# A change to a kernel

A Trainium2 kernel in raw Bass. Each change is traced through the code before it is run; then its result is given, and at the end why.

## The inputs

The reference program's inputs, by name, type and shape:

~~~text
L0_attn_x: float32 [32, 512, 256]
L0_attn_decay_logit: float32 [256]
L0_attn_W: float32 [256, 256]
L0_attn_b: float32 [256]
L0_attn_conv_w: float32 [256, 1, 5]
L0_attn_conv_b: float32 [256]
L0_ffn_Wp1: float32 [256, 128]
L0_ffn_bp1: float32 [128]
L0_ffn_Wp2: float32 [128, 8]
L0_ffn_bp2: float32 [8]
L0_ffn_W1: float32 [8, 256, 512]
L0_ffn_b1: float32 [8, 512]
L0_ffn_W2: float32 [8, 512, 256]
L0_ffn_b2: float32 [8, 256]
L0_ffn_Wo: float32 [256, 256]
L0_ffn_bo: float32 [256]
L0_c: float32 [32, 256]
L0_wmod: float32 [256, 1536]
~~~

## The kernel

This version passes the check below. Parts that the changes do not touch are left out, as marked.

~~~python
import concourse.bass as bass
from concourse import mybir
from contextlib import ExitStack
def adaln_attention_ffn_kernel(nc, x, decay_logit, W, b, conv_w, conv_b, Wp1, bp1, Wp2, bp2,
                               W1, b1, W2, b2, Wo, bo, c_in, wmod, out):
    f32 = mybir.dt.float32
    f32r = mybir.dt.float32r
    u32 = mybir.dt.uint32
    ALU = mybir.AluOpType
    ACT = mybir.ActivationFunctionType
    P = 128
    B, T, D = x.shape
    E, _, F = W1.shape
    NAV = Wp1.shape[1]
    TAPS = conv_w.shape[2]
    PAD = (TAPS - 1) // 2
    TT = T // P
    DC = D // P
# ... lines 19 to 30 stand in the diff
    def tok(dram):
        return dram.rearrange("(t p) d -> p t d", p=P)
    with ExitStack() as ctx:
        def sb(name, shape, dt=f32):
            return ctx.enter_context(nc.sbuf_tensor(name, shape, dt))
        def bank(name):
            return ctx.enter_context(nc.psum_tensor(name, [P, 512], f32))
# ... lines 38 to 43 stand in the diff
        fresh = sb("fresh", [P, DC])
        w_nat = sb("w_nat", [P, DC, D])
        mixT = sb("mixT", [P, DC, D])
        taps = sb("taps", [P, DC, TAPS])
        bias_b = sb("bias_b", [P, DC])
        bias_c = sb("bias_c", [P, DC])
        bias_bc = sb("bias_bc", [P, DC])
        wp1 = sb("wp1", [P, DC, NAV])
        bp1_sb = sb("bp1_sb", [P, 1])
        wp2 = sb("wp2", [P, E])
        bp2_sb = sb("bp2_sb", [1, E])
        wo = sb("wo", [P, DC, D])
        b1_all = sb("b1_all", [P, E, FC])
        b2_all = sb("b2_all", [P, DC, E])
        bo_all = sb("bo_all", [E, D])
        c_nat = sb("c_nat", [B, D])
        silu_cT = sb("silu_cT", [P, DC, B])
        wmod_sb = sb("wmod_sb", [P, DC, 6 * D])
        mods = sb("mods", [P, B, MODS])
        gate_raw = sb("gate_raw", [P, DC, B])
        gate_sign = sb("gate_sign", [P, DC, B])
        gate_size = sb("gate_size", [P, DC, B])
        gate = sb("gate", [P, DC, B])
        gb_raw = sb("gb_raw", [B, D])
        gb_sign = sb("gb_sign", [B, D])
        gb_size = sb("gb_size", [B, D])
        gb_rows = sb("gb_rows", [B, D])
# ... lines 71 to 79 stand in the diff
        x_sb = sb("x_sb", [P, 2, TT, D])
        modc = sb("modc", [P, 2, MODS])
        st1 = sb("st1", [P, TT, 6])
        mv1 = sb("mv1", [P, TT, 2])
        ve1 = sb("ve1", [P, TT])
        rstd1 = sb("rstd1", [P, TT])
        mr1 = sb("mr1", [P, TT])
        nmr1 = sb("nmr1", [P, TT])
        xn1 = sb("xn1", [P, TT, D])
        h = sb("h", [P, DC, T + 2 * PAD])
        S = sb("S", [P, DC, T])
        r1T = sb("r1T", [P, DC, T])
        x1 = sb("x1", [P, 2, TT, D])
        st2 = sb("st2", [P, TT, 6])
        mv2 = sb("mv2", [P, TT, 2])
        ve2 = sb("ve2", [P, TT])
        rstd2 = sb("rstd2", [P, TT])
# ... lines 97 to 111 stand in the diff
        TR = [bank("TR0"), bank("TR1")]
        U = [bank("U0"), bank("U1")]
        Q = [bank("Q0"), bank("Q1")]
        s_setup = sem("s_setup")
        s_wmod = sem("s_wmod")
        s_w2 = [sem("s_w2a"), sem("s_w2b")]
        s_pool_const = sem("s_pool_const")
        s_pe_setup = sem("s_pe_setup")
# ... lines 120 to 133 stand in the diff
        stats1_ready = sem("stats1_ready")
        pool_rstd1 = sem("pool_rstd1")
        norm1_ready = sem("norm1_ready")
        xn1_ready = sem("xn1_ready")
        t1_done = sem("t1_done")
        h_ready = sem("h_ready")
        S_ready = sem("S_ready")
        mix_done = sem("mix_done")
        conv_step = sem("conv_step")
        conv_done = sem("conv_done")
        r1_ready = sem("r1_ready")
        t2_done = sem("t2_done")
        x1_ready = sem("x1_ready")
        dve_st2 = sem("dve_st2")
        stats2_ready = sem("stats2_ready")
        pool_rstd2 = sem("pool_rstd2")
        norm2_ready = sem("norm2_ready")
        xn2_ready = sem("xn2_ready")
        t3_done = sem("t3_done")
        hid_ready = sem("hid_ready")
        r_nav = sem("r_nav")
        nav_ready = sem("nav_ready")
        r_logits = sem("r_logits")
# ... lines 157 to 176 stand in the diff
                slot(2 * m + 1, m, 1)
            for i in range(B - 4, B + 1):
                slot(i, i // 2, i % 2)
        def inside(i, off):
            return not isinstance(i, int) or 0 <= i + off < B
        block = ctx.enter_context(nc.Block())
        @block.sync
        def _(sp):
            def load_x(i, half, par):
                wait(sp, x1_ready, 2 * (i - 1))
                sp.dma_start(x_sb[:, par], tok(x[bass.ds(i, 1)].rearrange("o t d -> (o t) d"))).then_inc(x_loaded[par], 16)
            load_x(0, 0, 0)
            load_x(1, 0, 1)
            small = [(decay[:, :], decay_logit.rearrange("(c p) -> p c", p=P)),
# ... lines 191 to 193 left out
                     (bias_b[:, :], b.rearrange("(c p) -> p c", p=P)),
                     (bias_c[:, :], conv_b.rearrange("(c p) -> p c", p=P)),
                     (wp1[:, :, :], Wp1.rearrange("(c p) n -> p c n", p=P)),
                     (bp1_sb[:, :], bp1.rearrange("(p o) -> p o", o=1)),
                     (wp2[:, :], Wp2),
                     (bp2_sb[:, :], bp2.rearrange("(o e) -> o e", o=1)),
                     (wo[:, :, :], Wo.rearrange("(c p) d -> p c d", p=P)),
                     (bo_all[:, :], bo.rearrange("(o d) -> o d", o=1).to_broadcast([E, D]))]
            with nc.allow_non_contiguous_dma(reason="small vectors onto partitions"):
                for dst, src in small:
                    sp.dma_start(dst, src).then_inc(s_setup, 16)
                for e in range(E):
                    sp.dma_start(b1_all[:, e, :], b1[e].rearrange("(c p) -> p c", p=P)).then_inc(s_setup, 16)
# ... lines 207 to 226 stand in the diff
                    sp.wait_ge(s_setup, SETUP_LOADED)
# ... lines 228 to 236 stand in the diff
                if inside(i, -1):
                    for k in range(HB):
                        sp.wait_ge(o_ready, HB * (i - 1) + k + 1)
                        ts = slice(k * TPB, (k + 1) * TPB)
                        sp.dma_start(tok(out[bass.ds(i - 1, 1)].rearrange("o t d -> (o t) d"))[:, ts], o_sb[:, 1 - par, ts]).then_inc(stored[1 - par], 16)
                if inside(i, 3) and inside(i, 1):
                    load_x(i + 3, half + 1, 1 - par)
            slots(sp, slot)
            for q in stored:
                sp.wait_ge(q, 16 * HB * B // 2)
        @block.gpsimd
        def _(pool):
            nc.gpsimd.memset(ident[:, :], 0.0).then_inc(s_pool_const, 1)
            nc.gpsimd.memset(eps_t[:, :], EPS).then_inc(s_pool_const, 1)
            nc.gpsimd.memset(minus_half[:, :], -0.5).then_inc(s_pool_const, 1)
            nc.gpsimd.memset(minus_one[:, :], -1.0).then_inc(s_pool_const, 1)
            nc.gpsimd.memset(ones_r[:, :].bitcast(f32), 1.0).then_inc(s_pool_const, 1)
            nc.gpsimd.memset(beta_w[:, :, :].bitcast(f32), 0.0).then_inc(s_pool_const, 1)
            nc.gpsimd.memset(h[:, :, :], 0.0).then_inc(s_pool_const, 1)
            pool.wait_ge(s_pool_const, 7)
            nc.gpsimd.affine_select(out=ident[:, :], in_=ident[:, :], compare_op=ALU.not_equal, fill=1.0,
                                    base=0, pattern=[[-1, P]], channel_multiplier=1).then_inc(s_pool_const, 1)
            def norm_scale(b_, stats_ready, consumed, mv, ve, rstd, mr, nmr, steps, ready):
                pool.wait_ge(stats_ready, b_ + 1)
                wait(pool, consumed, TT * b_)
                nc.gpsimd.tensor_tensor(ve[:, :], mv[:, :, 1], eps_t[:, :], ALU.add).then_inc(steps, 1)
                pool.wait_ge(steps, 3 * b_ + 1)
                nc.gpsimd.tensor_tensor(rstd[:, :], ve[:, :], minus_half[:, :], ALU.pow).then_inc(steps, 1)
                pool.wait_ge(steps, 3 * b_ + 2)
                nc.gpsimd.tensor_tensor(mr[:, :], mv[:, :, 0], rstd[:, :], ALU.mult).then_inc(steps, 1)
# ... lines 267 to 276 stand in the diff
            act.wait_ge(s_setup, SETUP_LOADED)
            nc.scalar.activation(keep[:, :], decay[:, :], ACT.Sigmoid).then_inc(s_act_setup, 1)
            act.wait_ge(s_pe_setup, 1)
            for c in range(DC):
                nc.scalar.activation(silu_cT[:, c], Y[0][:, c * B:(c + 1) * B], ACT.Silu).then_inc(s_act_setup, 1)
            act.wait_ge(s_dve_setup, 1)
            act.wait_ge(s_pe_setup, 2)
# ... lines 284 to 300 stand in the diff
                for j in range(TT):
                    nc.scalar.activation(dst[:, j], src[:, j], ACT.Identity, bias=nmr[:, j:j + 1],
# ... lines 303 to 308 stand in the diff
                if inside(i, 1):
                    wait(act, t2_done, HB * (i + 1))
                    for c in range(DC):
                        act.wait_ge(conv_done, DC * (i + 1) + c + 1)
# ... lines 313 to 342 stand in the diff
            step = [0]
            def done(ins):
                ins.then_inc(s_dve_setup, 1)
                step[0] += 1
                return step[0]
            dve.wait_ge(s_act_setup, 1)
            done(nc.vector.tensor_scalar(fresh[:, :], keep[:, :], -1.0, 1.0, ALU.mult, ALU.add))
            dve.wait_ge(s_setup, SETUP_LOADED)
            n = done(nc.vector.tensor_tensor(bias_bc[:, :], bias_b[:, :], bias_c[:, :], ALU.add))
            dve.wait_ge(s_pe_setup, 3)
            view = TR[0][:, 0:5 * DC * B].rearrange("p (g c r) -> p g c r", g=5, c=DC)
            m4 = mods[:, :, :].rearrange("p r (g c) -> p g c r", c=DC)
            done(nc.vector.tensor_copy(m4[:, SA // DC], view[:, 0]))
            done(nc.vector.tensor_scalar_add(m4[:, CA // DC], view[:, 1], 1.0))
            done(nc.vector.tensor_copy(m4[:, SB // DC], view[:, 3]))
            done(nc.vector.tensor_scalar_add(m4[:, CB // DC], view[:, 4], 1.0))
            n = done(nc.vector.tensor_copy(gate_raw[:, :, :], view[:, 2]))
            dve.wait_ge(s_dve_setup, n)
            done(nc.vector.tensor_scalar(gate_sign[:, :, :], gate_raw[:, :, :], 0.0, 2.0, ALU.is_ge, ALU.mult))
            n = done(nc.vector.scalar_tensor_tensor(out=gate_size[:, :, :], in0=gate_raw[:, :, :], scalar=-1.0, in1=gate_raw[:, :, :], op0=ALU.mult, op1=ALU.max))
            dve.wait_ge(s_dve_setup, n)
            n = done(nc.vector.tensor_scalar_max(gate_size[:, :, :], gate_size[:, :, :], GATE_MIN))
            dve.wait_ge(s_dve_setup, n)
            n = done(nc.vector.scalar_tensor_tensor(out=gate[:, :, :], in0=gate_sign[:, :, :], scalar=-1.0,
                                                    in1=gate_size[:, :, :], op0=ALU.add, op1=ALU.mult))
            dve.wait_ge(s_pe_setup, 4)
            n = done(nc.vector.tensor_copy(gb_raw[:, :], TR[1][0:B, 0:D]))
            dve.wait_ge(s_dve_setup, n)
            done(nc.vector.tensor_scalar(gb_sign[:, :], gb_raw[:, :], 0.0, 2.0, ALU.is_ge, ALU.mult))
            n = done(nc.vector.scalar_tensor_tensor(out=gb_size[:, :], in0=gb_raw[:, :], scalar=-1.0, in1=gb_raw[:, :], op0=ALU.mult, op1=ALU.max))
            dve.wait_ge(s_dve_setup, n)
            n = done(nc.vector.tensor_scalar_max(gb_size[:, :], gb_size[:, :], GATE_MIN))
            dve.wait_ge(s_dve_setup, n)
            n = done(nc.vector.scalar_tensor_tensor(out=gb_rows[:, :], in0=gb_sign[:, :], scalar=-1.0,
                                                    in1=gb_size[:, :], op0=ALU.add, op1=ALU.mult))
            assert n == GATES_DONE
            for c in range(DC):
                done(nc.vector.tensor_copy(mods[:, :, GA + c], gate[:, c, :]))
                n = done(nc.vector.tensor_scalar(mods[:, :, GAB + c], gate[:, c, :], bias_bc[:, c:c + 1], None, ALU.mult))
            dve.wait_ge(s_pe_setup, 5)
            n = done(nc.vector.tensor_tensor(beta[:, :], U[0][0:E, 0:D], bo_all[:, :], ALU.add))
            dve.wait_ge(s_dve_setup, n)
            n = done(nc.vector.tensor_scalar_mul(beta3[:, :], beta[:, :], OUT_SCALE))
            dve.wait_ge(s_dve_setup, n)
            n = done(nc.vector.tensor_copy(beta_parts[:, 0, :], beta3[:, :]))
            dve.wait_ge(s_dve_setup, n)
# ... lines 389 to 399 stand in the diff
                        if k == 0:
                            dve.wait_ge(mix_done, DC * b_ + c + 1)
                        else:
                            dve.wait_ge(conv_step, (TAPS - 1) * DC * b_ + DC * (k - 1) + c + 1)
                        ins = nc.vector.scalar_tensor_tensor(out=Y[c][:, :], in0=h[:, c, k:k + T], scalar=taps[:, c, k:k + 1],
                                                             in1=Y[c][:, :], op0=ALU.mult, op1=ALU.add)
                        ins.then_inc(conv_step if k < TAPS - 1 else conv_done, 1)
            def router(b_, par):
                dve.wait_ge(r_logits, b_ + 1)
                nc.vector.tensor_tensor(logits[:, :], TR[0][0:1, 8:8 + E], bp2_sb[:, :], ALU.add).then_inc(dve_router, 1)
                count = snapped(dve, 2 * b_ + 1)
                dve.wait_ge(s_pool_const, 8)
                dve.wait_ge(dve_router, count)
                nc.vector.max(top8[:, :], logits[:, :]).then_inc(dve_router, 1)
                count = snapped(dve, 2 * b_ + 2)
                dve.wait_ge(s_pool_const, 8)
                dve.wait_ge(dve_router, count)
                nc.vector.max_index(sel8[:, par], top8[:, :], logits[:, :]).then_inc(sel_ready, 1)
            def residual2(b_, half, par):
                for k in range(HB):
                    ts = slice(k * TPB, (k + 1) * TPB)
                    if k == 0:
                        dve.wait_ge(gb_loaded[par], 16 * (half + 1))
                        wait(dve, stored[par], 16 * HB * half)
                    dve.wait_ge(down_done, HB * b_ + k + 1)
                    nc.vector.tensor_tensor(o_sb[:, par, ts], Q[k][:, :].rearrange("p (t d) -> p t d", d=D),
                                            gb_bc[:, par:par + 1].to_broadcast([P, TPB, D]), ALU.mult).then_inc(scaled, 1)
                    dve.wait_ge(scaled, HB * b_ + k + 1)
                    nc.vector.tensor_tensor(o_sb[:, par, ts], o_sb[:, par, ts], x1[:, par, ts], ALU.add).then_inc(o_ready, 1)
            def stats1(b_, half, par):
                wait(dve, hid_ready, DC * (b_ - 1))
                nc.vector.tensor_copy(modc[:, par:par + 1, :], mods[:, bass.ds(b_, 1), :]).then_inc(modc_ready, 1)
                dve.wait_ge(x_loaded[par], 16 * (half + 1))
                for j in range(TT):
                    nc.vector.bn_stats(st1[:, j], x_sb[:, par, j]).then_inc(dve_st1, 1)
                used, full = snapped(dve, b_), snapped(dve, TT * (b_ + 1))
                dve.wait_ge(s_pool_const, 8)
                wait(dve, norm1_ready, used)
                dve.wait_ge(dve_st1, full)
                for j in range(TT):
                    ins = nc.vector.bn_aggr(mv1[:, j], st1[:, j])
                ins.then_inc(stats1_ready, 1)
            def residual1(b_, par):
                wait(dve, o_ready, HB * (b_ - 1))
                for k in range(HB):
                    ts = slice(k * TPB, (k + 1) * TPB)
                    dve.wait_ge(t2_done, HB * b_ + k + 1)
                    nc.vector.tensor_tensor(x1[:, par, ts], x_sb[:, par, ts], TR[k][:, :].rearrange("p (t d) -> p t d", d=D),
                                            ALU.add).then_inc(x1_ready, 1)
                for j in range(TT):
                    dve.wait_ge(x1_ready, HB * b_ + j // TPB + 1)
                    nc.vector.bn_stats(st2[:, j], x1[:, par, j]).then_inc(dve_st2, 1)
                used, full = snapped(dve, b_), snapped(dve, TT * (b_ + 1))
                dve.wait_ge(s_pool_const, 8)
                wait(dve, norm2_ready, used)
                dve.wait_ge(dve_st2, full)
                for j in range(TT):
                    ins = nc.vector.bn_aggr(mv2[:, j], st2[:, j])
                ins.then_inc(stats2_ready, 1)
            def scan(b_):
                wait(dve, mix_done, DC * b_)
                for c in range(DC):
                    dve.wait_ge(h_ready, DC * b_ + c + 1)
                    nc.vector.tensor_tensor_scan(S[:, c], keep[:, c:c + 1].to_broadcast([P, T]), h[:, c, PAD:PAD + T],
# ... lines 464 to 481 stand in the diff
            mm = nc.tensor.matmul
            pe.wait_ge(s_pool_const, 8)
            pe.wait_ge(s_setup, SETUP_LOADED)
            for c in range(DC):
                ins = nc.tensor.transpose(Y[0][:, c * B:(c + 1) * B], c_nat[:, c * P:(c + 1) * P], ident[0:B, 0:B])
            ins.then_inc(s_pe_setup, 1)
            for d in range(DC):
                for e in range(DC):
                    ins = nc.tensor.transpose(Y[1][:, d * D + e * P:d * D + (e + 1) * P], w_nat[:, e, d * P:(d + 1) * P], ident[:, :])
            ins.then_inc(s_pe_setup, 1)
            pe.wait_ge(s_act_setup, 1 + DC)
            pe.wait_ge(s_wmod, 16)
            for g in range(5):
                for d in range(DC):
                    col = (g * DC + d) * B
                    for c in range(DC):
                        ins = mm(TR[0][:, col:col + B], wmod_sb[:, c, g * D + d * P:g * D + (d + 1) * P], silu_cT[:, c],
                                 start=(c == 0), stop=(c == DC - 1))
            ins.then_inc(s_pe_setup, 1)
            for c in range(DC):
                ins = mm(TR[1][0:B, 0:D], silu_cT[:, c], wmod_sb[:, c, 5 * D:6 * D], start=(c == 0), stop=(c == DC - 1))
            ins.then_inc(s_pe_setup, 1)
            for c in range(DC):
# ... lines 505 to 528 stand in the diff
                    tj = slice(j * P, (j + 1) * P)
# ... lines 530 to 561 stand in the diff
                    for k in range(HB):
                        for t in range(TPB):
                            j = k * TPB + t
                            for c in range(DC):
                                ins = nc.tensor.transpose(TR[k][:, t * D + c * P:t * D + (c + 1) * P],
                                                          r1T[:, c, j * P:(j + 1) * P], ident[:, :])
                        ins.then_inc(t2_done, 1)
                if inside(i, 2):
# ... lines 570 to 589 stand in the diff
_INS = ['L0_attn_x', 'L0_attn_decay_logit', 'L0_attn_W', 'L0_attn_b', 'L0_attn_conv_w', 'L0_attn_conv_b',
        'L0_ffn_Wp1', 'L0_ffn_bp1', 'L0_ffn_Wp2', 'L0_ffn_bp2', 'L0_ffn_W1', 'L0_ffn_b1', 'L0_ffn_W2', 'L0_ffn_b2',
        'L0_ffn_Wo', 'L0_ffn_bo', 'L0_c', 'L0_wmod']
_OUTS = [((32, 512, 256), 'float32')]
def kernel(**inputs):
    import numpy as _np
    import concourse.bacc as _bacc
    from concourse import mybir as _mybir
    from concourse.bass_utils import run_bass_kernel_spmd as _run
    nc = _bacc.Bacc("TRN2", target_bir_lowering=False, num_devices=1)
    arrays, args = {}, []
    for name in _INS:
        a = _np.ascontiguousarray(inputs[name])
        arrays[f"in_{name}_dram"] = a
        args.append(nc.dram_tensor(f"in_{name}_dram", a.shape, _mybir.dt.from_np(a.dtype), kind="ExternalInput").ap())
    for i, (shape, dtype) in enumerate(_OUTS):
        dt = _mybir.dt.from_np(_np.dtype(dtype))
        args.append(nc.dram_tensor(f"out_{i}_dram", shape, dt, kind="ExternalOutput").ap())
    adaln_attention_ffn_kernel(nc, *args)
    r = _run(nc, [arrays], core_ids=[0])
    got = tuple(r.results[0][f"out_{i}_dram"] for i in range(len(_OUTS)))
    return got[0]
~~~

## The check

Each version is built for the chip and then run in the instruction-level simulator with its race detector on. The run must end, and the outputs must be finite and agree with the reference within bounds. A version can fail by a data race, a semaphore race, a deadlock, NaN or inf, wrong values, a read of memory that it has not written, or a refusal by the build. The simulator fills memory that was never written with NaN and refuses most reads of bytes that still belong to an earlier tile.

## Change 1, to the kernel above

~~~diff
--- before.py
+++ after.py
@@ -19,12 +19,16 @@
     FC = F // P
     TPB = 512 // D
     HB = TT // TPB
+    GP = 2
     EPS = 1e-5
     OUT_SCALE = 0.3
     GATE_MIN = 0.25
     CA, SA, GA, GAB, CB, SB = (DC * n for n in range(6))
     MODS = 6 * DC
-    PACK = FC * D + FC
+    UP = DC * F
+    DOWN = FC * D
+    PACK = 2 * DOWN + FC
+    up_table = nc.dram_tensor("up_table", (E, P, 2 * UP), f32, kind="Internal").ap()
     down_table = nc.dram_tensor("down_table", (E, P, PACK), f32, kind="Internal").ap()
     beta_table = nc.dram_tensor("beta_table", (E, 2, D), f32, kind="Internal").ap()
     gate_table = nc.dram_tensor("gate_table", (B, D), f32, kind="Internal").ap()
@@ -38,6 +42,7 @@
         def sem(name):
             return ctx.enter_context(nc.semaphore(name))
         ident = sb("ident", [P, P])
+        ident_r = sb("ident_r", [P, P], f32r)
         ones_r = sb("ones_r", [P, P], f32r)
         decay = sb("decay", [P, DC])
         keep = sb("keep", [P, DC])
@@ -71,9 +76,9 @@
         beta = sb("beta", [E, D])
         beta3 = sb("beta3", [E, D])
         beta_parts = sb("beta_parts", [E, 2, D], f32r)
+        w1_nat = sb("w1_nat", [P, 2, UP])
         w2_nat = sb("w2_nat", [P, 2, FC, D])
-        w2T = sb("w2T", [P, 2, DC, F])
-        pack = sb("pack", [P, 2, PACK])
+        w2T = sb("w2T", [P, DC, F])
         eps_t = sb("eps_t", [P, TT])
         minus_half = sb("minus_half", [P, TT])
         minus_one = sb("minus_one", [P, TT])
@@ -97,15 +102,19 @@
         mr2 = sb("mr2", [P, TT])
         nmr2 = sb("nmr2", [P, TT])
         xn2 = sb("xn2", [P, TT, D])
-        hid = sb("hid", [P, 2, DC, T])
+        hid = sb("hid", [P, DC, T])
+        hid_hi = sb("hid_hi", [P, 2, DC, T], f32r)
+        hid_lo = sb("hid_lo", [P, 2, DC, T], f32r)
         nav = sb("nav", [P, 1])
         logits = sb("logits", [1, E])
         top8 = sb("top8", [1, 8])
         sel8 = sb("sel8", [1, 2, 8], u32)
-        up_w = sb("up_w", [P, 2, DC, F])
-        down_w = sb("down_w", [P, 2, PACK])
+        up_w = sb("up_w", [P, 2, 2 * UP], f32r)
+        down_w = sb("down_w", [P, 2, PACK], f32r)
         beta_w = sb("beta_w", [P, 2, D], f32r)
-        hg = sb("hg", [P, FC, T])
+        g = sb("g", [P, FC, T])
+        g_hi = sb("g_hi", [P, FC, T], f32r)
+        g_lo = sb("g_lo", [P, FC, T], f32r)
         gb_bc = sb("gb_bc", [P, 2, D])
         o_sb = sb("o_sb", [P, 2, TT, D])
         Y = [bank("Y0"), bank("Y1")]
@@ -120,14 +129,20 @@
         s_act_setup = sem("s_act_setup")
         s_dve_setup = sem("s_dve_setup")
         s_tables = sem("s_tables")
+        s_w1 = [sem("s_w1a"), sem("s_w1b")]
+        s_ident_r = sem("s_ident_r")
         s_w2T_mm = sem("s_w2T_mm")
         s_w2T_cp = sem("s_w2T_cp")
         s_comb = sem("s_comb")
-        s_pack = sem("s_pack")
-        s_packed_out = [sem("s_packed_a"), sem("s_packed_b")]
+        s_up_hi = sem("s_up_hi")
+        s_up_lo = sem("s_up_lo")
+        s_down_hi = sem("s_down_hi")
+        s_down_lo = sem("s_down_lo")
+        s_saved = [sem("s_saved0"), sem("s_saved1")]
         x_loaded = [sem("x_loaded0"), sem("x_loaded1")]
         gb_loaded = [sem("gb_loaded0"), sem("gb_loaded1")]
-        w_loaded = [sem("w_loaded0"), sem("w_loaded1")]
+        up_loaded = [sem("up_loaded0"), sem("up_loaded1")]
+        down_loaded = [sem("down_loaded0"), sem("down_loaded1")]
         stored = [sem("stored0"), sem("stored1")]
         modc_ready = sem("modc_ready")
         dve_st1 = sem("dve_st1")
@@ -157,20 +172,29 @@
         dve_router = sem("dve_router")
         sel_ready = sem("sel_ready")
         up_done = sem("up_done")
-        gelu_ready = sem("gelu_ready")
+        gelu_out = sem("gelu_out")
+        g_hi_ready = sem("g_hi_ready")
+        g_lo_ready = sem("g_lo_ready")
+        g_lo_dve = sem("g_lo_dve")
+        hid_hi_ready = sem("hid_hi_ready")
+        hid_lo_ready = sem("hid_lo_ready")
         down_done = sem("down_done")
         scaled = sem("scaled")
         o_ready = sem("o_ready")
         SETUP_LOADED = 16 * (12 + E + DC)
         GATES_DONE = 16
         SETUP_STEPS = GATES_DONE + 2 * DC + 4
+        EXPERTS_AT = {(-3, "start"): (0, 1, 2), (-2, "middle"): (3,), (-2, "end"): (4,),
+                      (-1, "start"): (5,), (-1, "middle"): (6,), (-1, "end"): (7,)}
+        def experts_at(i, place):
+            return EXPERTS_AT.get((i, place), ()) if isinstance(i, int) else ()
         def wait(eng, s, v):
             if not isinstance(v, int) or v > 0:
                 eng.wait_ge(s, v)
         def snapped(eng, v):
             return v if isinstance(v, int) else eng.snap(eng.to_reg(v), min_val=0, max_val=4096)
         def slots(eng, slot):
-            for i in range(-2, 4):
+            for i in range(-3, 4):
                 slot(i, i // 2, i % 2)
             with eng.Fori(2, B // 2 - 2) as m:
                 slot(2 * m, m, 0)
@@ -207,20 +231,27 @@
                 for c in range(DC):
                     sp.dma_start(b2_all[:, c, :], b2[:, c * P:(c + 1) * P].rearrange("e p -> p e")).then_inc(s_setup, 16)
             sp.dma_start(wmod_sb[:, :, :], wmod.rearrange("(c p) n -> p c n", p=P)).then_inc(s_wmod, 16)
-            for e in range(E):
-                wait(sp, s_w2T_mm, e - 1)
-                sp.dma_start(w2_nat[:, e % 2], W2[e].rearrange("(c p) d -> p c d", p=P)).then_inc(s_w2[e % 2], 16)
+            for e in range(E + 1):
+                if e < E:
+                    wait(sp, s_w2T_mm, e - 1)
+                    sp.dma_start(w2_nat[:, e % 2], W2[e].rearrange("(c p) d -> p c d", p=P)).then_inc(s_w2[e % 2], 16)
+                    wait(sp, s_up_lo, e - 1)
+                    sp.dma_start(w1_nat[:, e % 2].rearrange("p (c f) -> p c f", c=DC),
+                                 W1[e].rearrange("(c p) f -> p c f", p=P)).then_inc(s_w1[e % 2], 16)
                 if e >= 1:
-                    wait(sp, s_pack, e * 2)
-                    sp.dma_start(down_table[e - 1], pack[:, (e - 1) % 2]).then_inc(s_packed_out[(e - 1) % 2], 16)
-            wait(sp, s_pack, E * 2)
-            sp.dma_start(down_table[E - 1], pack[:, (E - 1) % 2]).then_inc(s_packed_out[(E - 1) % 2], 16)
+                    q = (e - 1) % 2
+                    sp.wait_ge(s_up_lo, e)
+                    sp.dma_start(up_table[e - 1], up_w[:, q].bitcast(f32)).then_inc(s_saved[q], 16)
+                    sp.wait_ge(s_down_lo, 2 * e)
+                    sp.dma_start(down_table[e - 1, :, 0:2 * DOWN], down_w[:, q, 0:2 * DOWN].bitcast(f32)).then_inc(s_saved[q], 16)
+            with nc.allow_non_contiguous_dma(reason="up biases behind the down weights"):
+                sp.dma_start(down_table[:, :, 2 * DOWN:PACK].rearrange("e p f -> p e f"), b1_all[:, :, :]).then_inc(s_tables, 16)
             sp.wait_ge(s_dve_setup, SETUP_STEPS)
             sp.dma_start(gate_table, gb_rows[:, :]).then_inc(s_tables, 16)
             sp.dma_start(beta_table, beta_parts[:, :, :].bitcast(f32)).then_inc(s_tables, 16)
-            sp.wait_ge(s_tables, 32)
-            for q in s_packed_out:
-                sp.wait_ge(q, 16 * E // 2)
+            sp.wait_ge(s_tables, 48)
+            for q in s_saved:
+                sp.wait_ge(q, 16 * E)
             def slot(i, half, par):
                 if inside(i, 0):
                     used, chosen = snapped(sp, HB * (i - 1)), snapped(sp, i + 1)
@@ -228,9 +259,9 @@
                     wait(sp, down_done, used)
                     sp.wait_ge(sel_ready, chosen)
                     e = sp.value_load(sel8[0:1, par, 0:1], min_val=0, max_val=E - 1)
-                    sp.dma_start(up_w[:, par], W1[bass.ds(e, 1)].rearrange("o (c p) f -> p (o c) f", p=P)).then_inc(w_loaded[par], 16)
-                    sp.dma_start(down_w[:, par], down_table[bass.ds(e, 1)].rearrange("o p n -> p (o n)")).then_inc(w_loaded[par], 16)
-                    sp.dma_start(beta_w[0:2, par].bitcast(f32), beta_table[bass.ds(e, 1)].rearrange("o k d -> (o k) d")).then_inc(w_loaded[par], 16)
+                    sp.dma_start(up_w[:, par].bitcast(f32), up_table[bass.ds(e, 1)].rearrange("o p n -> p (o n)")).then_inc(up_loaded[par], 16)
+                    sp.dma_start(down_w[:, par].bitcast(f32), down_table[bass.ds(e, 1)].rearrange("o p n -> p (o n)")).then_inc(down_loaded[par], 16)
+                    sp.dma_start(beta_w[0:2, par].bitcast(f32), beta_table[bass.ds(e, 1)].rearrange("o k d -> (o k) d")).then_inc(down_loaded[par], 16)
                 if inside(i, 1):
                     wait(sp, scaled, HB * i)
                     sp.dma_start(gb_bc[:, 1 - par], gate_table[bass.ds(i + 1, 1)].to_broadcast([P, D])).then_inc(gb_loaded[1 - par], 16)
@@ -267,10 +298,27 @@
                 pool.wait_ge(steps, 3 * b_ + 3)
                 nc.gpsimd.tensor_tensor(nmr[:, :], mr[:, :], minus_one[:, :], ALU.mult).then_inc(ready, 1)
             def slot(i, half, par):
-                if inside(i, 2):
-                    norm_scale(i + 2, stats1_ready, xn1_ready, mv1, ve1, rstd1, mr1, nmr1, pool_rstd1, norm1_ready)
+                opp = 1 - par
+                if inside(i, 0):
+                    wait(pool, down_done, HB * (i - 1))
+                    for c in range(DC):
+                        pool.wait_ge(hid_hi_ready, DC * i + c + 1)
+                        nc.gpsimd.tensor_tensor(hid_lo[:, par, c], hid[:, c], hid_hi[:, par, c].bitcast(f32),
+                                                ALU.subtract).then_inc(hid_lo_ready, 1)
+                def g_low(f):
+                    pool.wait_ge(g_hi_ready, FC * i + f + 1)
+                    nc.gpsimd.tensor_tensor(g_lo[:, f], g[:, f], g_hi[:, f].bitcast(f32), ALU.subtract).then_inc(g_lo_ready, 1)
+                if inside(i, 0):
+                    wait(pool, down_done, HB * i)
+                    for f in range(GP // 2):
+                        g_low(f)
                 if inside(i, 1):
                     norm_scale(i + 1, stats2_ready, xn2_ready, mv2, ve2, rstd2, mr2, nmr2, pool_rstd2, norm2_ready)
+                if inside(i, 0):
+                    for f in range(GP // 2, GP):
+                        g_low(f)
+                if inside(i, 3):
+                    norm_scale(i + 3, stats1_ready, xn1_ready, mv1, ve1, rstd1, mr1, nmr1, pool_rstd1, norm1_ready)
             slots(pool, slot)
         @block.scalar
         def _(act):
@@ -284,17 +332,14 @@
             for c in range(DC):
                 nc.scalar.activation(mixT[:, c], Y[1][:, c * D:(c + 1) * D], ACT.Copy,
                                      scale=fresh[:, c:c + 1]).then_inc(s_act_setup, 1)
-            for e in range(E):
+            def expert(e):
+                act.wait_ge(s_w1[e % 2], 16 * (e // 2 + 1))
+                wait(act, s_saved[e % 2], 32 * (e // 2))
+                nc.scalar.copy(up_w[:, e % 2, 0:UP], w1_nat[:, e % 2]).then_inc(s_up_hi, 1)
                 for k in range(2):
                     act.wait_ge(s_comb, 2 * e + k + 1)
-                    if e >= 2 and k == 0:
-                        act.wait_ge(s_packed_out[e % 2], 16 * (e // 2))
-                    n = FC // 2 * D
-                    ins = nc.scalar.activation(pack[:, e % 2, k * n:(k + 1) * n], Q[k][:, :], ACT.Copy, scale=OUT_SCALE)
-                    if k == 0:
-                        ins.then_inc(s_pack, 1)
-                    else:
-                        nc.scalar.copy(pack[:, e % 2, FC * D:], b1_all[:, e, :]).then_inc(s_pack, 1)
+                    nc.scalar.activation(down_w[:, e % 2, k * DOWN // 2:(k + 1) * DOWN // 2], Q[k][:, :], ACT.Copy,
+                                         scale=OUT_SCALE).then_inc(s_down_hi, 1)
             def normalise(b_, src, dst, rstd, nmr, scale_ready, used, ready):
                 act.wait_ge(scale_ready, b_ + 1)
                 wait(act, used, DC * b_)
@@ -303,6 +348,8 @@
                                          scale=rstd[:, j:j + 1]).then_inc(ready, 1)
             def slot(i, half, par):
                 opp = 1 - par
+                for e in experts_at(i, "start"):
+                    expert(e)
                 if inside(i, 0):
                     act.wait_ge(r_nav, i + 1)
                     nc.scalar.activation(nav[:, :], TR[0][:, 0:1], ACT.Gelu, bias=bp1_sb[:, 0:1]).then_inc(nav_ready, 1)
@@ -313,30 +360,44 @@
                         nc.scalar.activation(r1T[:, c], Y[c][:, :], ACT.Identity, bias=modc[:, opp, GAB + c:GAB + c + 1],
                                              scale=modc[:, opp, GA + c:GA + c + 1]).then_inc(r1_ready, 1)
                 if inside(i, 2):
-                    normalise(i + 2, x_sb[:, par], xn1, rstd1, nmr1, norm1_ready, t1_done, xn1_ready)
                     wait(act, conv_done, DC * (i + 2))
                     act.wait_ge(modc_ready, i + 3)
                     for c in range(DC):
                         act.wait_ge(t1_done, DC * (i + 2) + c + 1)
                         nc.scalar.activation(h[:, c, PAD:PAD + T], Y[c][:, :], ACT.Identity, bias=modc[:, par, SA + c:SA + c + 1],
                                              scale=modc[:, par, CA + c:CA + c + 1]).then_inc(h_ready, 1)
+                for e in experts_at(i, "middle"):
+                    expert(e)
                 def gelus(f0, f1):
                     for f in range(f0, f1):
                         act.wait_ge(up_done, FC * i + f + 1)
-                        nc.scalar.activation(hg[:, f], U[f % 2][:, :], ACT.Gelu,
-                                             bias=down_w[:, par, FC * D + f:FC * D + f + 1]).then_inc(gelu_ready, 1)
-                if inside(i, 0):
+                        nc.scalar.activation(g[:, f], U[f % 2][:, :], ACT.Gelu,
+                                             bias=down_w[:, par, 2 * DOWN + f:2 * DOWN + f + 1].bitcast(f32)).then_inc(gelu_out, 1)
+                        act.wait_ge(gelu_out, FC * i + f + 1)
+                        nc.scalar.copy(g_hi[:, f], g[:, f]).then_inc(g_hi_ready, 1)
+                if inside(i, 0):
+                    act.wait_ge(down_loaded[par], 32 * (half + 1))
                     wait(act, down_done, HB * i)
                     gelus(0, FC // 2)
                 if inside(i, 1):
                     normalise(i + 1, x1[:, opp], xn2, rstd2, nmr2, norm2_ready, t3_done, xn2_ready)
                 if inside(i, 0):
                     gelus(FC // 2, FC)
-                if inside(i, 1):
+                if inside(i, 3):
+                    normalise(i + 3, x_sb[:, opp], xn1, rstd1, nmr1, norm1_ready, t1_done, xn1_ready)
+                for e in experts_at(i, "end"):
+                    expert(e)
+                if inside(i, 1):
+                    wait(act, hid_lo_ready, DC * (i + 1))
+                    wait(act, r_nav, i + 1)
+                    wait(act, down_done, HB * i)
                     for c in range(DC):
                         act.wait_ge(t3_done, DC * (i + 1) + c + 1)
-                        nc.scalar.activation(hid[:, opp, c], TR[c][:, :], ACT.Identity, bias=modc[:, opp, SB + c:SB + c + 1],
+                        nc.scalar.activation(hid[:, c], TR[c][:, :], ACT.Identity, bias=modc[:, opp, SB + c:SB + c + 1],
                                              scale=modc[:, opp, CB + c:CB + c + 1]).then_inc(hid_ready, 1)
+                    for c in range(DC):
+                        act.wait_ge(hid_ready, DC * (i + 1) + c + 1)
+                        nc.scalar.copy(hid_hi[:, opp, c], hid[:, c]).then_inc(hid_hi_ready, 1)
             slots(act, slot)
         @block.vector
         def _(dve):
@@ -389,11 +450,23 @@
             n = done(nc.vector.tensor_tensor(beta_parts[:, 1, :], beta3[:, :], beta_parts[:, 0, :].bitcast(f32), ALU.subtract))
             dve.wait_ge(s_dve_setup, n)
             assert n == SETUP_STEPS
-            for e in range(E):
+            nc.vector.tensor_copy(ident_r[:, :], ident[:, :]).then_inc(s_ident_r, 1)
+            def down_low(e):
+                for k in range(2):
+                    cols = slice(k * DOWN // 2, (k + 1) * DOWN // 2)
+                    dve.wait_ge(s_down_hi, 2 * e + k + 1)
+                    nc.vector.scalar_tensor_tensor(out=down_w[:, e % 2, DOWN + cols.start:DOWN + cols.stop], in0=Q[k][:, :],
+                                                   scalar=OUT_SCALE, in1=down_w[:, e % 2, cols].bitcast(f32),
+                                                   op0=ALU.mult, op1=ALU.subtract).then_inc(s_down_lo, 1)
+            def expert(e):
                 dve.wait_ge(s_w2T_mm, e + 1)
-                wait(dve, s_comb, 2 * (e - 1))
+                wait(dve, s_comb, 2 * e)
                 for c in range(DC):
-                    nc.vector.tensor_copy(w2T[:, e % 2, c], Y[c][:, :]).then_inc(s_w2T_cp, 1)
+                    nc.vector.tensor_copy(w2T[:, c], U[c][:, :]).then_inc(s_w2T_cp, 1)
+                dve.wait_ge(s_up_hi, e + 1)
+                nc.vector.tensor_tensor(up_w[:, e % 2, UP:2 * UP], w1_nat[:, e % 2], up_w[:, e % 2, 0:UP].bitcast(f32),
+                                        ALU.subtract).then_inc(s_up_lo, 1)
+                down_low(e)
             def conv(b_):
                 for k in range(TAPS):
                     for c in range(DC):
@@ -464,18 +537,29 @@
                                                  0.0, ALU.mult, ALU.add).then_inc(S_ready, 1)
             def slot(i, half, par):
                 opp = 1 - par
+                for e in experts_at(i, "start"):
+                    expert(e)
                 if inside(i, 1):
                     conv(i + 1)
                 if inside(i, 0):
                     router(i, par)
-                if inside(i, 2):
-                    stats1(i + 2, half + 1, par)
                 if inside(i, -1):
                     residual2(i - 1, half - 1 if par == 0 else half, opp)
                 if inside(i, 1):
                     residual1(i + 1, opp)
+                for e in experts_at(i, "middle"):
+                    expert(e)
                 if inside(i, 2):
                     scan(i + 2)
+                if inside(i, 3):
+                    stats1(i + 3, half + 2 if par else half + 1, opp)
+                if inside(i, 0):
+                    wait(dve, down_done, HB * i)
+                    for f in range(GP, FC):
+                        dve.wait_ge(g_hi_ready, FC * i + f + 1)
+                        nc.vector.tensor_tensor(g_lo[:, f], g[:, f], g_hi[:, f].bitcast(f32), ALU.subtract).then_inc(g_lo_dve, 1)
+                for e in experts_at(i, "end"):
+                    expert(e)
             slots(dve, slot)
         @block.tensor
         def _(pe):
@@ -505,24 +589,28 @@
                 ins = mm(U[0][0:E, 0:D], b2_all[:, c], wo[:, c], start=(c == 0), stop=(c == DC - 1))
             ins.then_inc(s_pe_setup, 1)
             pe.wait_ge(s_act_setup, 1 + 2 * DC)
-            for e in range(E):
+            pe.wait_ge(s_dve_setup, SETUP_STEPS)
+            pe.wait_ge(s_ident_r, 1)
+            def expert(e):
                 pe.wait_ge(s_w2[e % 2], 16 * (e // 2 + 1))
                 wait(pe, s_w2T_cp, DC * e)
                 for c in range(DC):
                     for f in range(FC):
-                        ins = nc.tensor.transpose(Y[c][:, f * P:(f + 1) * P], w2_nat[:, e % 2, f, c * P:(c + 1) * P], ident[:, :])
+                        ins = nc.tensor.transpose(U[c][:, f * P:(f + 1) * P], w2_nat[:, e % 2, f, c * P:(c + 1) * P], ident[:, :])
                 ins.then_inc(s_w2T_mm, 1)
                 pe.wait_ge(s_w2T_cp, DC * (e + 1))
-                wait(pe, s_pack, 2 * e)
+                wait(pe, s_down_lo, 2 * e)
                 for k in range(2):
                     for f in range(FC // 2):
                         fk = k * FC // 2 + f
                         for c in range(DC):
-                            ins = mm(Q[k][:, f * D:(f + 1) * D], w2T[:, e % 2, c, fk * P:(fk + 1) * P], wo[:, c],
+                            ins = mm(Q[k][:, f * D:(f + 1) * D], w2T[:, c, fk * P:(fk + 1) * P], wo[:, c],
                                      start=(c == 0), stop=(c == DC - 1))
                     ins.then_inc(s_comb, 1)
-            pe.wait_ge(s_pack, 2 * E)
-            pe.wait_ge(s_dve_setup, SETUP_STEPS)
+            def three(out_, w_hi, w_lo, m_hi, m_lo, start, stop):
+                mm(out_, w_lo, m_hi, start=start, stop=False)
+                mm(out_, w_hi, m_lo, start=False, stop=False)
+                return mm(out_, w_hi, m_hi, start=False, stop=stop)
             def down(b_, par, k):
                 for t in range(TPB):
                     j = k * TPB + t
@@ -530,32 +618,32 @@
                     cols = Q[k][:, t * D:(t + 1) * D]
                     mm(cols, ones_r[:, :], beta_w[:, par], start=True, stop=False)
                     for c in range(DC):
-                        mm(Q[k][:, t * D + c * P:t * D + (c + 1) * P], hid[:, par, c, tj], ident[:, :], start=False, stop=False)
+                        for part in (hid_lo, hid_hi):
+                            mm(Q[k][:, t * D + c * P:t * D + (c + 1) * P], part[:, par, c, tj], ident_r[:, :], start=False, stop=False)
                     for f in range(FC):
-                        ins = mm(cols, hg[:, f, tj], down_w[:, par, f * D:(f + 1) * D], start=False, stop=(f == FC - 1))
+                        ins = three(cols, g_hi[:, f, tj], g_lo[:, f, tj], down_w[:, par, f * D:(f + 1) * D],
+                                    down_w[:, par, DOWN + f * D:DOWN + (f + 1) * D], False, f == FC - 1)
                 ins.then_inc(down_done, 1)
             def slot(i, half, par):
                 opp = 1 - par
-                if inside(i, 1):
-                    pe.wait_ge(S_ready, DC * (i + 2))
-                    for e in range(DC):
-                        for d in range(DC):
-                            ins = mm(Y[e][:, :], mixT[:, d, e * P:(e + 1) * P], S[:, d], start=(d == 0), stop=(d == DC - 1))
-                        ins.then_inc(mix_done, 1)
+                for e in experts_at(i, "start"):
+                    expert(e)
+                if inside(i, -1):
+                    pe.wait_ge(down_loaded[opp], 32 * (half if par == 0 else half + 1))
+                    pe.wait_ge(g_lo_ready, GP * i)
+                    pe.wait_ge(g_lo_dve, (FC - GP) * i)
+                    wait(pe, scaled, HB * (i - 1))
+                    down(i - 1, opp, 0)
                 if inside(i, 0):
                     pe.wait_ge(hid_ready, DC * (i + 1))
                     for c in range(DC):
-                        ins = mm(TR[0][:, 0:1], wp1[:, c], hid[:, par, c, T - 1:T], start=(c == 0), stop=(c == DC - 1))
+                        ins = mm(TR[0][:, 0:1], wp1[:, c], hid[:, c, T - 1:T], start=(c == 0), stop=(c == DC - 1))
                     ins.then_inc(r_nav, 1)
                 if inside(i, -1):
-                    pe.wait_ge(gelu_ready, FC * i)
-                    wait(pe, scaled, HB * (i - 2) + HB)
-                    down(i - 1, opp, 0)
+                    down(i - 1, opp, 1)
                 if inside(i, 0):
                     pe.wait_ge(nav_ready, i + 1)
                     mm(TR[0][0:1, 8:8 + E], nav[:, :], wp2[:, :], start=True, stop=True).then_inc(r_logits, 1)
-                if inside(i, -1):
-                    down(i - 1, opp, 1)
                 if inside(i, 1):
                     wait(pe, sel_ready, i + 1)
                     pe.wait_ge(r1_ready, DC * (i + 2))
@@ -570,20 +658,35 @@
                     wait(pe, r1_ready, DC * (i + 2))
                     for c in range(DC):
                         for j in range(TT):
-                            pe.wait_ge(xn1_ready, TT * (i + 2) + j + 1)
+                            if c == 0:
+                                pe.wait_ge(xn1_ready, TT * (i + 2) + j + 1)
                             ins = nc.tensor.transpose(Y[c][:, j * P:(j + 1) * P], xn1[:, j, c * P:(c + 1) * P], ident[:, :])
                         ins.then_inc(t1_done, 1)
-                if inside(i, 0):
-                    pe.wait_ge(w_loaded[par], 48 * (half + 1))
+                for e in experts_at(i, "middle"):
+                    expert(e)
+                if inside(i, 0):
+                    pe.wait_ge(up_loaded[par], 16 * (half + 1))
+                    pe.wait_ge(hid_lo_ready, DC * (i + 1))
                     for f in range(FC):
-                        wait(pe, gelu_ready, FC * i + f - 1)
+                        wait(pe, gelu_out, FC * i + f - 1)
                         for c in range(DC):
-                            ins = mm(U[f % 2][:, :], up_w[:, par, c, f * P:(f + 1) * P], hid[:, par, c], start=(c == 0), stop=(c == DC - 1))
+                            w = c * F + f * P
+                            ins = three(U[f % 2][:, :], up_w[:, par, w:w + P], up_w[:, par, UP + w:UP + w + P],
+                                        hid_hi[:, par, c], hid_lo[:, par, c], c == 0, c == DC - 1)
                         ins.then_inc(up_done, 1)
+                if inside(i, 2):
+                    pe.wait_ge(S_ready, DC * (i + 3))
+                    for e in range(DC):
+                        for d in range(DC):
+                            ins = mm(Y[e][:, :], mixT[:, d, e * P:(e + 1) * P], S[:, d], start=(d == 0), stop=(d == DC - 1))
+                        ins.then_inc(mix_done, 1)
+                for e in experts_at(i, "end"):
+                    expert(e)
                 if inside(i, 1):
                     for c in range(DC):
                         for j in range(TT):
-                            pe.wait_ge(xn2_ready, TT * (i + 1) + j + 1)
+                            if c == 0:
+                                pe.wait_ge(xn2_ready, TT * (i + 1) + j + 1)
                             ins = nc.tensor.transpose(TR[c][:, j * P:(j + 1) * P], xn2[:, j, c * P:(c + 1) * P], ident[:, :])
                         ins.then_inc(t3_done, 1)
             slots(pe, slot)
~~~

### Trace

1. The diff, hunk by hunk.
- Constants: GP, UP, DOWN, larger PACK, new DRAM `up_table`. Shapes used below: B=32, T=512, D=256, so TT=4, DC=2, TPB=2, HB=2. Q[k] receives `FC // 2 * D` = 512 columns, so FC=4, F=512, UP=DOWN=1024, PACK=2052. `EXPERTS_AT` names experts 0 to 7 and `E + DC` setup loads stay, so E=8.
- Buffers: `ident_r`, `w1_nat`, `hid_hi`, `hid_lo`, `g`, `g_hi`, `g_lo` are added; `up_w` and `down_w` double and become f32r; `pack` goes; `w2T` and `hid` lose their parity.
- Semaphores: the pack and w_loaded families are replaced by `s_w1`, `s_up_*`, `s_down_*`, `s_saved`, `up_loaded`, `down_loaded`, and the g and hid families.
- `slots` now starts at -3; experts are spread over slots -3 to -1.
- SP: table building is rewritten, weight loads are split.
- Pool: hid_lo, part of g_lo, and norm1 for i+3 instead of i+2.
- ACT: expert halves, g_hi, hid_hi, norm1 for i+3 before the hid block.
- DVE: expert halves, stats1 for i+3 placed late, g_lo.
- PE: experts in slots, three-term matmuls, the mix moved to batch i+2.

2. Space. The listed SBUF buffers come to roughly 180 KiB per partition. The large new ones are `up_w` 16384 bytes, `down_w` 16416, `g`, `g_hi` and `g_lo` 24576, `hid_hi` and `hid_lo` 16384, `w1_nat` 8192. The Trainium skill's SBUF page gives about 208 KiB usable, and the margin is well over 5 KiB. The PSUM banks remain Y, TR, U and Q, two each, eight in all.

3. Table building. For e=2, ACT refills `up_w[0]` after `wait(act, s_saved[e % 2], 32 * (e // 2))` = 32, meaning both stores of expert 0. SP issues the next stores on that semaphore only after `s_up_lo` reaches 3, which follows ACT's write. Each `s_saved` ends at 4 experts × 2 stores × 16 = 128, equal to `16 * E`. `w1_nat` slot e is reloaded after `s_up_lo` ≥ e-1, by which both readers of expert e-2 have finished. The tables wait of 48 matches three DMAs. These close.

4. Operands. `hid_lo` and `g_lo` on Pool touch SBUF only. `down_low` takes one PSUM input, Q[k], and one SBUF input. The f32r operands of `three` and `down` are f32r on both sides; `wp1` with `hid` is f32 on both. Expert transposes in U[c] follow DVE's read of U[0] for `beta`, since PE waits `s_dve_setup, SETUP_STEPS`. No fault here.

5. Slot indices of the moved stats1. `stats1(i + 3, half + 2 if par else half + 1, opp)`: at i=-3, half=-2, par=1 gives batch 0, half 0, buffer 0. At i=-2, half=-1, par=0 gives batch 1, half 0, buffer 1. At i=-1, half=-1, par=1 gives batch 2, half 1, buffer 0. The indices are right. What remains is whether its waits can be met so much earlier.

6. Waits in stats1. It opens with `wait(dve, hid_ready, DC * (b_ - 1))`. For b=0 the value is -2 and for b=1 it is 0, so neither waits. For b=2, in slot -1, DVE waits `hid_ready` ≥ 2. Each batch adds DC=2, so the value 2 needs batch 0's hid. Where is that written?

7. Only ACT increments `hid_ready`, in the `inside(i, 1)` block: `nc.scalar.activation(hid[:, c], TR[c][:, :], ...).then_inc(hid_ready, 1)`. Batch 0 belongs to i=-1, the same slot. ACT's order there is expert 5, r1 of batch 0, h of batch 1, expert 6, normalise xn2 of batch 0, then `if inside(i, 3): normalise(i + 3, ..., norm1_ready, t1_done, xn1_ready)`, then expert 7, then the hid block. So normalise(2) stands before the first `hid_ready` increment.

8. normalise(2) executes `act.wait_ge(scale_ready, b_ + 1)`, that is `norm1_ready` ≥ 3. Pool raises it in `norm_scale(i + 3, stats1_ready, ...)`, after `pool.wait_ge(stats_ready, b_ + 1)`, that is `stats1_ready` ≥ 3. DVE raises that third count only with the last `bn_aggr` of stats1(2), which lies behind the `hid_ready` ≥ 2 wait. The cycle is DVE stats1(2) → ACT hid(0) → ACT normalise(2) → Pool norm_scale(2) → DVE stats1(2).

9. Could another increment satisfy it? `norm1_ready` gets one increment per batch from Pool, so batches 0 and 1 leave it at 2. `hid_ready` has no other incrementing line, and ACT's wait is an instruction in its own stream, ahead of the hid block. Nothing breaks the cycle. In the old order stats1(i+2) ran in slot i and needed `hid_ready` ≥ DC*(i+1), produced in slot i-1; moving it to i+3 raised the threshold to the current slot's product.

10. A second wait in the same function: `dve.wait_ge(x_loaded[par], 16 * (half + 1))` = 32 on `x_loaded[0]`. SP's early calls are `load_x(0, 0, 0)` and `load_x(1, 0, 1)`, giving 16 each. `load_x(2)` is called only in SP's slot -1, since `inside(i, 3) and inside(i, 1)` first holds there. Before its slots SP must pass `sp.wait_ge(s_up_lo, e)` with e=8. The eighth `s_up_lo` comes from DVE's expert 7 at (-1, "end"), after stats1(2) in DVE's stream. That is a second, independent cycle.

11. Are slots before -1 reachable? Slot -3 does experts 0 to 2 and stats1(0), slot -2 does expert 3, scan(0), stats1(1) and expert 4, with `x_loaded` of 16 available from the early loads. SP's expert loop follows these without needing a slot. Mix(0) on PE follows scan(0), and conv(0) comes in slot -1. The run therefore progresses into slot -1 and then stops; the lines left out of `small` are setup loads whose count is fixed by `SETUP_LOADED`.

12. Weighing. Two cycles, each certain on every schedule, stop DVE in slot -1 at stats1(2); the `hid_ready` wait is met first. No race or illegal operand was found in the work before it. The forecast is that ACT, Pool, DVE and SP wait on one another for ever before any output is stored.

Verdict before the run: it deadlocks (chance of passing: 3 in 100).

### Result

The version deadlocked.

~~~text
DeadlockException: Deadlock detected!
simulate(): machine quiescent with 10 timeline(s) still parked — deadlock:
  Core 0: PL waits for DVE, DVE waits for ACT, ACT waits for PL.
  The program has branches, so an instruction said to be still to come may never run.
  Core 0: PL is stuck at I-604 (EventSemaphore, just before kernel.py:293): stats1_ready (Sem133) is 2 and must be >= 3. DVE I-1795 (BNStatsAggregate, kernel.py:513) would add 1, but comes 9 instructions after I-1783, where DVE is stuck; 7 more instructions would add to it.
  Core 0: DVE is stuck at I-1783 (TensorCopy, kernel.py:504): hid_ready (Sem152) is 0 and must be >= 2. ACT I-1041 (Activation, kernel.py:396) would add 1, but comes 9 instructions after I-1028, where ACT is stuck; 19 more instructions would add to it.
  Core 0: ACT is stuck at I-1028 (EventSemaphore, just before kernel.py:347): norm1_ready (Sem135) is 2 and must be >= 3. PL I-611 (TensorTensor, kernel.py:299) would add 1, but comes 4 instructions after I-604, where PL is stuck; 7 more instructions would add to it.
  Core 0: SP is stuck at I-134 (DMACopy, kernel.py:244): s_up_lo (Sem116) is 7 and must be >= 8. DVE I-1801 (TensorTensor, kernel.py:467) would add 
~~~

## Trying a fix

Steps 6 to 8 found it: DVE waits `hid_ready` 0/2, ACT `norm1_ready` 2/3, Pool `stats1_ready` 2/3. Step 10 found SP's `s_up_lo` 7/8. The `modc` copy must return to batch i+2 without delaying statistics, and batch 2's load must precede SP's wait for expert 7.

~~~diff
--- before.py
+++ after.py
@@ -245,4 +245,6 @@
                     sp.wait_ge(s_down_lo, 2 * e)
                     sp.dma_start(down_table[e - 1, :, 0:2 * DOWN], down_w[:, q, 0:2 * DOWN].bitcast(f32)).then_inc(s_saved[q], 16)
+                if e == E - 1:
+                    load_x(2, 1, 0)
             with nc.allow_non_contiguous_dma(reason="up biases behind the down weights"):
                 sp.dma_start(down_table[:, :, 2 * DOWN:PACK].rearrange("e p f -> p e f"), b1_all[:, :, :]).then_inc(s_tables, 16)
@@ -271,5 +273,5 @@
                         ts = slice(k * TPB, (k + 1) * TPB)
                         sp.dma_start(tok(out[bass.ds(i - 1, 1)].rearrange("o t d -> (o t) d"))[:, ts], o_sb[:, 1 - par, ts]).then_inc(stored[1 - par], 16)
-                if inside(i, 3) and inside(i, 1):
+                if inside(i, 3) and inside(i, 0):
                     load_x(i + 3, half + 1, 1 - par)
             slots(sp, slot)
@@ -500,7 +502,8 @@
                     dve.wait_ge(scaled, HB * b_ + k + 1)
                     nc.vector.tensor_tensor(o_sb[:, par, ts], o_sb[:, par, ts], x1[:, par, ts], ALU.add).then_inc(o_ready, 1)
-            def stats1(b_, half, par):
+            def modulation(b_, par):
                 wait(dve, hid_ready, DC * (b_ - 1))
                 nc.vector.tensor_copy(modc[:, par:par + 1, :], mods[:, bass.ds(b_, 1), :]).then_inc(modc_ready, 1)
+            def stats1(b_, half, par):
                 dve.wait_ge(x_loaded[par], 16 * (half + 1))
                 for j in range(TT):
@@ -544,4 +547,6 @@
                 if inside(i, 0):
                     router(i, par)
+                if inside(i, 2):
+                    modulation(i + 2, par)
                 if inside(i, -1):
                     residual2(i - 1, half - 1 if par == 0 else half, opp)
~~~

In slot i the copy for batch i+2 needs `hid_ready` only through batch i, made in slot i-1, and precedes ACT's use of it. SP issues batch 2's load after `s_up_lo` 7, by when `residual1(0)` has run, and slot -1 no longer repeats it, so counts stay. The statistics keep their early place. The remaining risk is a race or wrong value in the steady slots that the deadlock hid; the traced waits there close. Chance of passing: 86 in 100.

The patched version passed the check.

The run confirms that both cycles are gone and that no race or wrong value shows in the steady slots; the patched version was not run on a chip. The patch cures the fault and keeps the early statistics; only the `modc` copy returns to batch i+2. "must precede SP's wait for expert 7" holds while expert 7 stays at `(-1, "end")`. By the printed waits, the first hunk could also stand just before `if e >= 1:`. No hunk was run alone.

## Why change 1 failed

The rule comes from the code: a wait can never be met when the increment it needs depends, through the other engines' streams, on an instruction that stands behind the wait in its own stream. Before the change, `stats1(i + 2, ...)` in slot i needed only hid made in slot i-1. The second cycle falls under the same rule. Batch 2's statistics then ran in slot 0 and the experts were finished before the slots, so a load issued in SP's slot -1 held nothing up. A chip would hang too, since these are the program's own semaphore waits.

The trace in hindsight. Steps 6 to 8 decided it, naming the ring and its thresholds, all confirmed by the message. Step 10's second cycle fits where SP was parked; DVE stopped earlier, so its `x_loaded` wait was not reached. The patched version has neither cycle, and its load of batch 2 finds `x1_ready` ≥ 2 supplied by `residual1` for batch 0, earlier in DVE's slot -1. Step 11's reach into slot -1 is settled by `s_up_lo` at 7, since the seventh increment comes from expert 6 in DVE's slot -1.

To carry over. When a software-pipelined stage is moved earlier, recompute every wait inside it, including that of a side copy such as `modc` and that of its loads, and check that no producer depends, through any engine's stream, on that stage's own result or on anything else that stands behind the wait.
